# A change to a kernel

A Trainium2 kernel in raw Bass. Each change is traced through the code before it is run; then its result is given, and at the end why.

## The inputs

From the reference program:

~~~python
kernel_name = 'mk_recurrent_d1_jaxref_r4_8a5df0'
~~~

The reference program's inputs, by name, type and shape:

~~~text
L0_attn_hidden_states: float32 [8, 512, 512]
L0_attn_Wqkv_w: float32 [4096, 512]
L0_attn_Wqkv_b: float32 [4096]
L0_attn_lambda_q1: float32 [128]
L0_attn_lambda_k1: float32 [128]
L0_attn_lambda_q2: float32 [128]
L0_attn_lambda_k2: float32 [128]
L0_attn_subln_w: float32 [256]
L0_attn_out_w: float32 [512, 2048]
L0_attn_out_b: float32 [512]
L0_ffn_weight: float32 [512, 512]
L0_ffn_bias: float32 [512]
~~~

## The kernel

This version passes the check below. Parts that the changes do not touch are left out, as marked.

~~~python
import math
from collections import namedtuple
from contextlib import ExitStack
import concourse.bass as bass
from concourse import mybir
F32 = mybir.dt.float32
F16 = mybir.dt.float16
BF16 = mybir.dt.bfloat16
I32 = mybir.dt.int32
ALU = mybir.AluOpType
ACT = mybir.ActivationFunctionType
AX = mybir.AxisListType
MAX_REDUCE = bass.bass_isa.ReduceOp.max
P = 128
B, S, HID = 8, 512, 512
NT = S // P
NC = HID // P
G = 4
CH = 4096
D = 128
E = 2 * D
QC, KC, VC = 0, 16, 24
OC = 16
STEPS = 8
NS = G * STEPS
# ... lines 26 to 28 left out
HID_ROOT = math.sqrt(HID) * 1.001
EXP_MASK = 0x7F800000
X_SCALE = 16.0
# ... lines 32 to 35 left out
AHEAD = 3
PH = 4 - AHEAD
# ... lines 38 to 40 left out
QUANT_AT = {(s + ds, slot): [(k + a, op) for a, op in ops] for s, k in ((1, 0), (3, 2)) for ds, slot, ops in (
    (0, "maxima", [(0, 0), (0, 1), (0, 2), (0, 3)]),
    (0, "projected", [(0, 4), (0, 5), (1, 0), (1, 1), (1, 2), (1, 3)]),
    (1, "projected", [(1, 4), (1, 5)]))}
# ... lines 45 to 47 left out
W_STEP = STEPS
PROJ_AT = (0, 0, 1, 2, 3, 4, 6, 7)
PROJ = [("k", 0), ("k", 1), ("q", 0), ("q", 1), ("q", 2), ("q", 3), ("v", 0), ("v", 1)]
LAST_PIECES = [[(0, 1), (1, 2), (2, 3), (3, 4), (4, 6), (6, 9), (9, 12), (12, 16)], [(0, 16)]]
LAST_STEP = 3 * STEPS - 2
def schedule(has_prev, has_next):
    steps = [[] for _ in range(NS)]
    for g in (1, 2, 3):
        at = PROJ_AT if g < 3 else (0, 0, 1, 1, 2, 3, 3, 4)
        for s, (kind, j) in zip(at, PROJ):
            steps[(g - 1) * STEPS + s].append((kind, g, j))
    for k in range(NT):
# ... lines 60 to 74 stand in the diff
        pieces = [(k, p) for k in range(NT - 2) for p in range(len(LAST_PIECES[k]))]
# ... lines 76 to 85 stand in the diff
        for step in steps:
            row = []
# ... lines 88 to 109 stand in the diff
                return f.n
    raise KeyError((kind, b, g, j))
WB = 2 * NC * G
# ... lines 113 to 120 stand in the diff
            order.append(("fill", i))
            i += 1
    return order + [("fill", m) for m in range(i, len(PROLOGUE))] + [("scores", 0)] + [("o", n) for n in range(OB)] \
        + [("ahead", 0)]
def build(nc, x_d, wqkv_d, bqkv_d, lq1_d, lk1_d, lq2_d, lk2_d, sub_d, ow_d, ob_d, fw_d, fb_d, out_d):
# ... lines 126 to 128 left out
    with ctx:
        def sb(name, shape, dt):
            return ctx.enter_context(nc.sbuf_tensor(name, shape, dt))
        def sem(name):
            return ctx.enter_context(nc.semaphore(name))
        wqkv = sb("wqkv", [P, 2, NC, CH], F16)
        wout = sb("wout", [P, 2, OC, HID], F16)
        wffn = sb("wffn", [P, NC, HID], BF16)
        xT = sb("xT", [P, 2, NC, S], F16)
        heads = sb("heads", [P, 8192], F32)
        qkv = sb("qkv", [P, 8192], F32)
        oT = heads[:].bitcast(F16).rearrange("p (c s t) -> p c s t", s=2, c=OC)
        qkv16 = qkv[:].bitcast(F16).rearrange("p (u n) -> p u n", u=2)
# ... lines 142 to 144 left out
        xin = sb("xin", [P, NT, HID], F32)
        aq = sb("aq", [P, NT, HID], BF16)
        aqT = sb("aqT", [P, NC, P], BF16)
        gate = sb("gate", [P, NT, HID], F32)
        pp = sb("pp", [P, S], F32)
        ph = sb("ph", [P, PH, 2 * S], F16)
        pT = sb("pT", [P, AHEAD, 2 * NT, P], F16)
        on = sb("on", [P, 2, 2, 2, P], F16)
        junk = sb("junk", [P, E], BF16)
        v32 = sb("v32", [P, 2, E], F32)
# ... lines 155 to 161 stand in the diff
        fbias = sb("fbias", [P, HID], F32)
# ... lines 163 to 168 stand in the diff
        amax = sb("amax", [P, G, 8], F32)
        scl = sb("scl", [P, G, 8], F32)
        bsc = sb("bsc", [P, G, 8], F32)
        ssc = sb("ssc", [P, 16], F32)
        small = sb("small", [P, 64], F32)
# ... lines 174 to 197 left out
        ps = ctx.enter_context(nc.psum_tensor("ps", [P, 8, 512], F32))
        fbank = [ps[:, 0, :], ps[:, 1, :]]
# ... lines 200 to 209 left out
        res_free = sem("res_free")
        consts = sem("consts")
# ... lines 212 to 230 left out
        pT_done = [sem(f"pT_done{u}") for u in range(AHEAD)]
# ... lines 232 to 239 left out
        fill_done = sem("fill_done")
        fill_hi = sem("fill_hi")
        fill_free = sem("fill_free")
# ... lines 243 to 247 left out
        gated = sem("gated")
        summed = sem("summed")
        stat1 = sem("stat1")
        stat2 = sem("stat2")
        veps = sem("veps")
# ... lines 253 to 258 stand in the diff
        round_done = sem("round_done")
        q_done = sem("q_done")
        block = ctx.enter_context(nc.Block())
        def wait(eng, s, value):
            if isinstance(value, int) and value <= 0:
                return
            eng.wait_ge(s, value)
        def slot(kind, n):
# ... lines 267 to 281 left out
        def _(sp):
            sp.dma_start(bnat[0:32, :], bqkv_d.rearrange("(c p) -> c p", p=P)).then_inc(ld_small, 16)
            sp.dma_start(bnat[32:34, :], sub_d.rearrange("(c p) -> c p", p=P)).then_inc(ld_small, 16)
            def load_w(n):
                c = tile_chunk(n)
                sp.dma_start(slot("w", n), wqkv_d[c * P:(c + 2) * P, :].rearrange("(a p) h -> p a h", p=P))\
                  .then_inc(ld_w[n], 16)
            sp.dma_start(xin[:], x_v[0]).then_inc(ld_x, 16)
            for n, v in enumerate((lq1_d, lk1_d, lq2_d, lk2_d)):
                sp.dma_start(lam4[:, n * D:(n + 1) * D], v.partition_broadcast(P)).then_inc(ld_lam, 16)
            for n in range(4):
                load_w(n)
            sp.dma_start(vbias[:].rearrange("p g e -> p (g e)"),
# ... lines 295 to 300 stand in the diff
            for n in range(8):
                sp.wait_ge(su_sq, n // 4 + 2)
                sp.wait_ge(su_pe, 2 * (n + 5))
                nb, half = n // 2, n % 2
                sp.dma_start(slot("o", n), ow_d[nb * P:(nb + 1) * P, half * 1024:(half + 1) * 1024]
                             .rearrange("p (a n) -> p a n", a=2)).then_inc(ld_ow[n], 16)
            def transpose_p(n):
                w = place(n)[3]
                wait(sp, ph_lo, n + 1)
                wait(sp, pv_done, n - AHEAD + 1)
                sp.dma_start_transpose(pT[:, n % AHEAD, 0:2 * w // P, :], ph[:, n % PH, 0:2 * w])\
                  .then_inc(pT_done[n % AHEAD], 16)
            def transpose_o(n):
                b, g, r, _ = place(n)
                i, h = r // 2, r % 2
                wait(sp, on_lo, n + 1)
                if b and g == 0:
                    sp.wait_ge(fill_done, fill_of("out", b, 0, i) + 1)
                c = 4 * g + 2 * h
                sp.dma_start_transpose(oT[:, c:c + 2, :, i * P:(i + 1) * P].rearrange("p c s t -> p (c s) t"),
                                       on[:, h].rearrange("p c s t -> p (c s t)")).then_inc(oT_done[h], 16)
            def residual(b, k):
                sp.dma_start(xres[:], x_v[b, :, k, :]).then_inc(ld_res, 16)
            def store(b, k):
                sp.wait_ge(summed, b * NT + k + 1)
                sp.dma_start(out_v[b, :, k, :], res[:]).then_inc(res_free, 16)
            for n in range(AHEAD - 1):
                transpose_p(n)
            for n in range(NSTEPS):
                b, s = n // NS, n % NS
                if n + AHEAD - 1 < NSTEPS:
                    transpose_p(n + AHEAD - 1)
                if n == NSTEPS - 1:
                    store(b, 0)
                    residual(b, 1)
                if n:
                    transpose_o(n - 1)
# ... lines 338 to 346 stand in the diff
                    if s < 9:
                        residual(b - 1, (s - 1) // 2)
                if b == B - 1 and s == LAST_STEP:
                    residual(b, 0)
            transpose_o(NSTEPS - 1)
            for k in range(1, NT):
                if k > 1:
                    residual(B - 1, k)
                store(B - 1, k)
            sp.wait_ge(res_free, 16 + 16 * B * NT)
        @block.tensor
        def _(pe):
            mm, tr = nc.tensor.matmul, nc.tensor.transpose
            def split3(out, pairs, start=True, stop=True):
                n = len(pairs)
                for j, ((ah, al), (bh, bl)) in enumerate(pairs):
                    mm(out, ah, bh, start=start and j == 0, stop=False)
                    mm(out, ah, bl, start=False, stop=False)
                    last = mm(out, al, bh, start=False, stop=stop and j == n - 1)
# ... lines 366 to 373 stand in the diff
                    last = split3(bank, [((wqkv[:, 0, a, ch], wqkv[:, 1, a, ch]), (xT[:, 0, a, :], xT[:, 1, a, :]))
                                         for a in range(NC)])
                elif kind == "v":
                    c = chunk_of(kind, g, 0)
                    ch = slice(c * P, (c + 2) * P)
                    for half in range(2):
                        tok = slice((2 * j + half) * P, (2 * j + half + 1) * P)
# ... lines 381 to 393 stand in the diff
                else:
                    tok = slice(j * P, (j + 1) * P)
                    pairs = [((oT[:, c, 0, tok], oT[:, c, 1, tok]), (wout[:, 0, c, :], wout[:, 1, c, :]))
                             for c in range(OC)]
                    first, end = LAST_PIECES[j][g] if kind == "last" else (0, OC)
                    heads_in = f.out // NT * (G * NT) + j + 1
                    if first < OC - 4:
                        for h in range(2):
                            pe.wait_ge(oT_done[h], 16 * (heads_in + (G - 2) * NT))
                        last = split3(bank, pairs[first:min(end, OC - 4)], start=first == 0, stop=False)
                    if end == OC:
                        for h in range(2):
                            pe.wait_ge(oT_done[h], 16 * (heads_in + (G - 1) * NT))
                        last = split3(bank, pairs[OC - 4:], start=False)
                last.then_inc(fill_done, 1)
            def scores(n):
                b, g, r, w = place(n)
                i, h = r // 2, r % 2
                if r < 2 and n >= 2:
                    pe.wait_ge(fill_free, fill_of("q", b, g, 2 * h + 1) + 1)
                wait(pe, ph_lo, n - 1)
                for m in range(2):
                    q, k = qT[g % 2], kT[g % 2]
                    tok = slice(i * P, w)
                    out = sc_ps[n % 2][:, m, 0:w]
                    qh, ql = q[:, 0, 2 * h + m, tok], q[:, 1, 2 * h + m, tok]
                    mm(out, qh, k[:, 0, m, 0:w], start=True, stop=False)
                    mm(out, qh, k[:, 1, m, 0:w], start=False, stop=False)
                    last = mm(out, ql, k[:, 0, m, 0:w], start=False, stop=True)
                last.then_inc(scores_done, 1)
            def attend(n):
                b, g, r, w = place(n)
                i, u, t = r // 2, n % 2, n % AHEAD
                if r in (0, 4):
                    pe.wait_ge(v_lo, 8 * b + 2 * g + (1 if r == 0 else 2))
                pe.wait_ge(pT_done[t], 16 * (n // AHEAD + 1))
                wait(pe, on_lo, n - 1)
# ... lines 431 to 446 stand in the diff
                if kind == "scores":
                    pe.wait_ge(fill_free, len(PROLOGUE) - 4)
                    scores(0)
                    continue
                if kind == "ahead":
                    pe.wait_ge(su_free, WB + OB)
                    pe.wait_ge(fill_free, len(PROLOGUE) - 2)
                    for a in range(1, AHEAD):
# ... lines 455 to 458 left out
                wait(pe, su_free, m - (SETUP_BANKS - 1))
                for c in range(4):
                    last = tr(setup_bank(m)[:, c * P:(c + 1) * P], slot(kind, n // 2)[:, n % 2, c * P:(c + 1) * P], ident[:])
                last.then_inc(su_pe, 1)
            for n in range(NSTEPS):
                b, s = n // NS, n % NS
# ... lines 465 to 480 stand in the diff
                fill(f)
        @block.scalar
        def _(act):
            run = nc.scalar.activation
            act.wait_ge(su_req, 1)
            run(lamv[:, 2:4], lamv[:, 0:2], ACT.Exp).then_inc(su_exp, 1)
            def square(n):
                t, a = n // 2, n % 2
                act.wait_ge(ld_w[t], 16)
                c, col = tile_chunk(t) + a, 2 * (t % 4) + a
                ins = run(wqkv[:, 0, :, c * P:(c + 1) * P], slot("w", t)[:, a, :].rearrange("p (a n) -> p a n", a=NC),
                          ACT.Square, accum_out=amax[:, t // 4, col:col + 1])
                if n % 8 == 7:
                    ins.then_inc(su_sq, 1)
            def w_high(n):
# ... lines 496 to 499 left out
                run(wqkv[:, 0, :, c * P:(c + 1) * P], setup_bank(n).rearrange("p (a n) -> p a n", a=NC),
                    ACT.Copy, scale=scl[:, t // 4, col:col + 1]).then_inc(su_hi, 1)
            def o_square(t):
                act.wait_ge(ld_ow[t], 16)
                nb, c0 = t // 2, t % 2 * 8
                ins = run(wout[:, 0, c0:c0 + 8, nb * P:(nb + 1) * P],
                          slot("o", t).rearrange("p a (c n) -> p (a c) n", n=P), ACT.Square,
# ... lines 507 to 509 left out
            def o_high(n):
                act.wait_ge(su_scale, G + 1)
                act.wait_ge(su_pe, WB + n + 1)
                nb, c0 = n // 4, n % 4 * 4
                v = setup_bank(WB + n).rearrange("p (c e n) -> p e c n", c=2, e=2)
                w = wout[:, 0, c0:c0 + 4, nb * P:(nb + 1) * P].rearrange("p (c e) n -> p e c n", e=2)
                for e in range(2):
                    last = run(w[:, e], v[:, e], ACT.Copy, scale=subs[:, e:e + 1])
# ... lines 518 to 532 stand in the diff
                elif kind == "ffn":
                    act.wait_ge(fill_free, n + 1)
                    wait(act, gate_done, f.gate)
                    wait(act, v_lo, f.v)
                    run(t2, gate[:, j, :], ACT.Tanh, scale=0.5).then_inc(tanh_done, 1)
            def exps(n):
                u, w = n % 2, place(n)[3]
                wait(act, eps_done, n - 5)
                for a, m in enumerate((1, 0)):
                    act.wait_ge(max_done, 2 * n + a + 1)
                    sc = sc_ps[u][:, m, 0:w]
                    if m == 0:
                        wait(act, comb_done, n)
                    run(sc if m else pp[:, 0:w], sc, ACT.Exp, bias=ebias[:, u, m:m + 1], scale=-1.0,
                        accum_out=psum_l[:, n % 6, m:m + 1]).then_inc(exp_done, 1)
            def p_hi(n):
                u, w = n % 2, place(n)[3]
                act.wait_ge(comb_done, n + 1)
                if n >= PH:
                    act.wait_ge(pT_done[(n - PH) % AHEAD], 16 * ((n - PH) // AHEAD + 1))
                run(ph[:, n % PH, 0:w], sc_ps[u][:, 1, 0:w], ACT.Copy, scale=sigma).then_inc(ph_hi, 1)
            def square_o(n):
                act.wait_ge(pv_done, n + 1)
                run(junk[:], o_ps[n % 2], ACT.Square, scale=SQ_SCALE, accum_out=sumsq[:, n % 2:n % 2 + 1])\
                    .then_inc(sq_done, 1)
            def normalised(n):
                h = n % 2
                act.wait_ge(norm_done, n + 1)
# ... lines 561 to 567 stand in the diff
                    fill(FIRST[n])
                elif kind == "w":
                    if n >= WB - 8:
                        o_square(n - (WB - 8))
                    elif n % 8 < 4:
                        for a in range(2):
                            square(n // 8 * 8 + 8 + 2 * (n % 8) + a)
                    w_high(n)
                elif kind == "scores":
                    exps(0)
                elif kind == "ahead":
                    for a in range(1, AHEAD):
                        p_hi(a - 1)
                        exps(a)
                else:
                    o_high(n)
            def layer_norm(k, n):
                act.wait_ge(centred, n + 1)
                run(xin[:, k, :], xin[:, k, :], ACT.Identity, scale=rstd[:, n % NT, 1:2], bias=rstd[:, n % NT, 2:3])\
# ... lines 587 to 596 stand in the diff
                    exps(n + AHEAD)
                for f in PLAN[n]:
# ... lines 599 to 604 stand in the diff
        def _(dve):
            ts, tt, stt = nc.vector.tensor_scalar, nc.vector.tensor_tensor, nc.vector.scalar_tensor_tensor
            links = [0]
            def link(ins):
# ... lines 609 to 611 left out
            def power_scale(out, value, power, done=None):
                link(ts(value, value, 2.0 ** -30, None, ALU.max))
                link(ts(value.bitcast(I32), value.bitcast(I32), EXP_MASK, None, ALU.bitwise_and))
                last = ts(out.bitcast(I32), value.bitcast(I32), -1.0, float((254 + power) << 23), ALU.mult, ALU.add)
                if done is not None:
                    last.then_inc(done, 1)
                    last = nc.vector.memset(apart, 0.0)
                link(last)
            def quantise(op, src, q1, q2, out, n):
# ... lines 621 to 625 left out
                if op == 0:
                    wait(dve, round_done, n)
                    ts(q1.bitcast(I32), src.bitcast(I32), EXP_MASK, None, ALU.bitwise_and).then_inc(q_link, 1)
                elif op == 1:
                    nc.vector.tensor_reduce(out=am[:, 0, :], in_=blk(src), axis=AX.X, op=ALU.max,
                                            apply_absolute_value=True).then_inc(q_link, 1)
                elif op == 2:
                    wait(dve, q_link, base + 2)
                    ts(bits[:, 1, :], bits[:, 0, :], EXP_MASK, None, ALU.bitwise_and).then_inc(q_link, 1)
                    wait(dve, q_link, base + 3)
                    ts(bits[:, 2, :], bits[:, 1, :], float(ROUND - (2 << 23)), None, ALU.add).then_inc(q_link, 1)
                elif op == 3:
                    wait(dve, q_link, base + 4)
                    stt(out=blk(q1.bitcast(I32)), in0=blk(q1.bitcast(I32)), scalar=float(ROUND),
                        in1=wide(bits[:, 2, :]), op0=ALU.add, op1=ALU.max).then_inc(step_done, 1)
                elif op == 4:
                    wait(dve, round_done, n + 1)
                    stt(out=blk(q2), in0=wide(am[:, 1, :]), scalar=1.5, in1=blk(q2), op0=ALU.mult,
                        op1=ALU.min).then_inc(q_link, 1)
                else:
                    wait(dve, q_link, base + 5)
                    stt(out=blk(out), in0=wide(am[:, 1, :]), scalar=-1.5, in1=blk(q2), op0=ALU.mult,
                        op1=ALU.max).then_inc(q_done, 1)
            dve.wait_ge(su_bT, 1)
            link(nc.vector.tensor_copy(bT, ps[:, 7, 0:34]))
            for c0, c1, col in ((KC, 8, 0), (QC, 16, 2), (VC, 8, 6)):
                last = nc.vector.tensor_copy(bgrp[:, :, col:col + c1 // G],
                                             bT[:, c0:c0 + c1].rearrange("p (g c) -> p g c", g=G))
            link(last)
            link(stt(out=babs, in0=bgrp, scalar=-1.0, in1=bgrp, op0=ALU.mult, op1=ALU.max))
            def scales(g):
# ... lines 657 to 661 left out
                ts(bsc[:, g, :], bgrp[:, g, :], X_SCALE, None, ALU.mult)
                s4 = ssc[:, 4 * g:4 * g + 4]
                for m in range(4):
                    tt(s4[:, m:m + 1], scl[:, g, 2 + m:3 + m], scl[:, g, m % 2:m % 2 + 1], ALU.mult)
                ts(vbias[:, g, :], vbias[:, g, :], scl[:, g, 6:7], X_SCALE, ALU.mult, ALU.mult)
# ... lines 667 to 672 left out
            def w_low(n):
# ... lines 674 to 676 left out
                stt(out=wqkv[:, 1, :, c * P:(c + 1) * P], in0=setup_bank(n).rearrange("p (a n) -> p a n", a=NC),
                    scalar=scl[:, t // 4, col:col + 1], in1=wqkv[:, 0, :, c * P:(c + 1) * P],
                    op0=ALU.mult, op1=ALU.subtract).then_inc(su_free, 1)
            def o_bound():
                dve.wait_ge(su_sq, G + 1)
# ... lines 682 to 684 left out
            def o_scales():
                dve.wait_ge(su_red, G + 1)
                link(tt(otmp[:, 4:5], otmp[:, 2:3], otmp[:, 3:4], ALU.mult))
                power_scale(otmp[:, 5:6], otmp[:, 4:5], 14)
                ts(subs, bT[:, 32:34], otmp[:, 5:6], 1.0 - LAMBDA_INIT, ALU.mult, ALU.mult).then_inc(su_scale, 1)
                link(nc.vector.reciprocal(otmp[:, 6:7], otmp[:, 5:6]))
                ts(obias[:], obias[:], 0.5, None, ALU.mult)
                link(ts(cout, otmp[:, 6:7], 0.5 / ON_SCALE, None, ALU.mult))
            def o_low(n):
# ... lines 694 to 698 left out
                for e in range(2):
                    last = stt(out=w[1][:, e], in0=v[:, e], scalar=subs[:, e:e + 1], in1=w[0][:, e],
                               op0=ALU.mult, op1=ALU.subtract)
                last.then_inc(su_free, 1)
            dve.wait_ge(ld_lam, 64)
            for m in range(2):
                last = tt(lam2[:, m * D:(m + 1) * D], lam4[:, 2 * m * D:(2 * m + 1) * D],
                          lam4[:, (2 * m + 1) * D:(2 * m + 2) * D], ALU.mult)
            link(last)
            nc.vector.tensor_reduce(out=lamv[:, 0:2], in_=lam2[:, 0:2 * D].rearrange("p (m d) -> p m d", m=2),
                                    axis=AX.X, op=ALU.add).then_inc(su_req, 1)
            def lambdas():
                dve.wait_ge(su_exp, 1)
                link(tt(lamv[:, 4:5], lamv[:, 2:3], lamv[:, 3:4], ALU.subtract))
                link(ts(lamv[:, 5:6], lamv[:, 4:5], LAMBDA_INIT, None, ALU.add))
                link(ts(neglam, lamv[:, 5:6], -1.0, None, ALU.mult))
                link(tt(lamv[:, 6:7], lamv[:, 5:6], neglam, ALU.max))
                link(ts(lamv[:, 7:8], lamv[:, 6:7], float(S), 1.0, ALU.mult, ALU.add))
                power_scale(sigma, lamv[:, 7:8], 14)
            def layer_norm(k, n, loaded):
                wait(dve, xn_done, n - NT + 1)
                if k == 0:
                    wait(dve, ld_x, loaded)
                nc.vector.bn_stats(stats[:, n % NT, :], xin[:, k, :]).then_inc(stat1, 1)
                wait(dve, stat1, n + 1)
                nc.vector.memset(apart, 0.0)
                nc.vector.bn_aggr(mv[:, n % NT, :], stats[:, n % NT, :]).then_inc(stat2, 1)
            def quantise_x(b, k, op):
                if (k, op) == (0, 0):
                    wait(dve, v_lo, STEPS * b + 2)
                    wait(dve, gate_done, b * NT)
                quantise(op, xin[:, k, :], t2 if b else res[:], xin[:, k, :], aq[:, k, :], b * NT + k + (NT if b else 0))
            def quantise_w(k, op):
                if (k, op) == (0, 0):
                    dve.wait_ge(ld_fw, 16)
# ... lines 734 to 765 stand in the diff
                    tt(gate[:, j, :], bank, fbias[:], ALU.add).then_inc(fill_free, 1)
                elif kind == "last" and LAST_PIECES[j][g][1] < OC:
                    dve.wait_ge(fill_done, n + 1)
                    nc.vector.memset(apart, 0.0).then_inc(fill_free, 1)
                else:
                    dve.wait_ge(fill_done, n + 1)
                    dve.wait_ge(res_free, 16 * (f.out + 1))
                    stt(out=res[:], in0=bank, scalar=cout, in1=obias[:], op0=ALU.mult, op1=ALU.add)\
                        .then_inc(fill_free, 1)
            def maxima(n, m):
                b, g, r, w = place(n)
                u = n % 2
                dve.wait_ge(scores_done, n + 1)
                c = 4 * g + 2 * (r % 2) + m
                sc = sc_ps[u][:, m, 0:w]
                nc.vector.tensor_tensor_reduce(sc, sc, mask[:, S - w:S], ssc[:, c:c + 1], BIG, ALU.add, ALU.min,
                                               ebias[:, u, m:m + 1]).then_inc(max_done, 1)
            def combine(n):
                u, w = n % 2, place(n)[3]
                dve.wait_ge(coef_done, n + 1)
                stt(out=sc_ps[u][:, 1, 0:w], in0=sc_ps[u][:, 1, 0:w], scalar=coef[:, u:u + 1], in1=pp[:, 0:w],
                    op0=ALU.mult, op1=ALU.add).then_inc(comb_done, 1)
            def p_lo(n):
                u, w = n % 2, place(n)[3]
                dve.wait_ge(ph_hi, n + 1)
                stt(out=ph[:, n % PH, w:2 * w], in0=sc_ps[u][:, 1, 0:w], scalar=sigma, in1=ph[:, n % PH, 0:w],
                    op0=ALU.mult, op1=ALU.subtract).then_inc(ph_lo, 1)
            def normalised_lo(n):
                h = n % 2
                dve.wait_ge(on_hi, n + 1)
                stt(out=on[:, h, :, 1, :], in0=o_ps[h].rearrange("p (c t) -> p c t", c=2),
                    scalar=norm[:, n % 6, 1:2], in1=on[:, h, :, 0, :], op0=ALU.mult, op1=ALU.subtract)\
                    .then_inc(on_lo, 1)
            for k in range(NT):
                layer_norm(k, k, 16)
                if k == 0:
                    lambdas()
# ... lines 803 to 808 stand in the diff
                if kind == "fill":
                    fill(FIRST[n])
                    if n == len(PROLOGUE) - 2:
                        o_bound()
                elif kind == "scores":
                    maxima(0, 1)
                    maxima(0, 0)
                elif kind == "ahead":
                    for a in range(1, AHEAD):
                        combine(a - 1)
                        maxima(a, 1)
                        p_lo(a - 1)
                        maxima(a, 0)
                elif kind == "w":
                    if n % 8 == 0:
                        scales(n // 8)
                    w_low(n)
                else:
                    if n == 0:
                        o_scales()
                    o_low(n)
# ... lines 830 to 849 stand in the diff
                    normalised_lo(n - 1)
                for f in PLAN[n]:
# ... lines 852 to 871 stand in the diff
                                    base=0, pattern=[[-1, P]], channel_multiplier=1).then_inc(consts, 1)
# ... lines 873 to 879 stand in the diff
                wait(pool, q_added, n + 1)
                pt(q2, q2, q1, ALU.subtract).then_inc(round_done, 1)
            def root(n):
                m, r = mv[:, n % NT, :], rstd[:, n % NT, :]
                wait(pool, stat2, n + 1)
                pt(r[:, 0:1], m[:, 1:2], eps, ALU.add).then_inc(veps, 1)
                wait(pool, veps, n + 1)
                pt(r[:, 1:2], r[:, 0:1], minushalf, ALU.pow).then_inc(rstd_done, 1)
                wait(pool, rstd_done, n + 1)
                nc.gpsimd.tensor_scalar(r[:, 2:3], m[:, 0:1], r[:, 1:2], minusone, ALU.mult, ALU.mult).then_inc(centred, 1)
# ... lines 890 to 894 left out
            def bounds(g):
# ... lines 896 to 899 left out
                link(pt(b, b, root_hid.broadcast_to([P, 8]), ALU.mult))
# ... lines 901 to 905 left out
            for g in range(1, G):
                bounds(g)
            def round_x(b, k):
                round_off(xin[:, k, :], t2 if b else res[:], xin[:, k, :], b * NT + k + (NT if b else 0))
            def v_low(g, j, nv):
                pool.wait_ge(v_hi, nv + 1)
                pt(vv[g % 2][:, 1, 2 * j:2 * j + 2, :], v32[:], vv[g % 2][:, 0, 2 * j:2 * j + 2, :],
                   ALU.subtract).then_inc(v_lo, 1)
# ... lines 914 to 918 left out
            def gating(f):
                pool.wait_ge(tanh_done, f.gate + 1)
                pt(t2, t2, one.broadcast_to([P, HID]), ALU.add).then_inc(tanh_one, 1)
                pool.wait_ge(tanh_one, f.gate + 1)
                pt(gate[:, f.j, :], t2, gate[:, f.j, :], ALU.mult).then_inc(gate_done, 1)
            def finish(f):
                pool.wait_ge(fill_free, f.n + 1)
                pt(res[:], res[:], gate[:, f.j, :], ALU.mult).then_inc(gated, 1)
                pool.wait_ge(gated, f.out + 1)
                pool.wait_ge(ld_res, (f.out + 1) * 16)
                pt(res[:], res[:], xres[:], ALU.add).then_inc(summed, 1)
            def eps_of(n):
# ... lines 931 to 935 left out
                nc.gpsimd.tensor_scalar(coef[:, n % 2:n % 2 + 1], recip[:], l1, neglam, ALU.mult, ALU.mult)\
                  .then_inc(coef_done, 1)
                wait(pool, on_lo, n - 5)
                nc.gpsimd.tensor_scalar(nr[:, 0:1], l1, l1, eg[:, g:g + 1], ALU.mult, ALU.mult).then_inc(eps_done, 1)
# ... lines 940 to 977 left out
def kernel(**inputs):
# ... lines 979 to 984 left out
    for name in _INS:
        a = _np.ascontiguousarray(inputs[name])
        arrays[f"in_{name}"] = a
        args.append(nc.dram_tensor(f"in_{name}", a.shape, _mybir.dt.from_np(a.dtype), kind="ExternalInput").ap())
    args.append(nc.dram_tensor("out_x", (B, S, HID), F32, kind="ExternalOutput").ap())
# ... lines 990 to 992 left out
~~~

## The check

Each version is built for the chip and then run in the instruction-level simulator with its race detector on. The run must end, and the outputs must be finite and agree with the reference within bounds. A version can fail by a data race, a semaphore race, a deadlock, NaN or inf, wrong values, a read of memory that it has not written, or a refusal by the build. The simulator fills memory that was never written with NaN and refuses most reads of bytes that still belong to an earlier tile. The race detector takes semaphore waits and drains, with what follows from them, as order. Queue order serves between TensorE's matmuls and transposes, except in the row-tile case below; on another engine it does not order a compute instruction's write after an earlier compute instruction's read, whatever the distance. It also counts as data races, when nothing orders them, two engines on one PSUM bank and 32-partition quadrant, reads included; two matmuls from different row tiles of one tiling mode into one bank and quadrant; and two Pool instructions in which different Q7 cores both read or both write the same 16 partitions, the cores being counted from each operand's start partition. A wait on an engine's compute instruction covers its earlier compute instructions. Most reads of SBUF or PSUM bytes last written under another tensor's name are refused, padding included.

## Change 1, to the kernel above

~~~diff
--- before.py
+++ after.py
@@ -60,15 +60,9 @@
         if has_prev:
             steps[2 * k + 1].append(("out", 0, k))
         first = FFN_STEP + k if has_next else LAST_STEP + 2 * k
-        steps[first].append(("aT", 0, k))
         steps[first + 1].append(("ffn", 0, k))
-    if not has_prev:
-        for k in range(NT):
-            steps[W_STEP + 2 + k].insert(0, ("wT", 0, k))
     if has_next:
         last = 3 * STEPS
-        for k in range(NT):
-            steps[last - NT + k].append(("xT", 0, k))
         for s, (kind, j) in zip(PROJ_AT, PROJ):
             steps[last + s].append((kind, 0, j))
     else:
@@ -76,10 +70,13 @@
         for s, (k, p) in enumerate(pieces):
             steps[LAST_STEP + s].insert(0, ("last", p, k))
     return steps
-PROLOGUE = [("xT", 0, k) for k in range(NT)] + [(kind, 0, j) for kind, j in PROJ]
-Fill = namedtuple("Fill", "kind g j n hi v ffn gate out")
+PROLOGUE = [(kind, 0, j) for kind, j in PROJ]
+X_SPLIT = {16: 0, 18: 1, 21: 2, 22: 3}
+X_TURN = {21: (0, 1), 22: (2,), 23: (3,)}
+Fill = namedtuple("Fill", "kind g j n hi v ffn gate out bank prev")
 def plan():
     n = hi = v = ffn = 0
+    used, held, bank = [-1, -1], None, 1
     rows = []
     for b in range(-1, B):
         steps = schedule(b > 0, b < B - 1) if b >= 0 else [PROLOGUE]
@@ -88,22 +85,32 @@
             for kind, g, j in step:
                 gate = 4 * b + j
                 out = 4 * b + (j if kind == "last" else j - NT)
-                row.append(Fill(kind, g, j, n, hi, v, ffn, gate, out))
+                bank = held if kind == "last" and g else 1 - (bank if held is None else held)
+                row.append(Fill(kind, g, j, n, hi, v, ffn, gate, out, bank, used[bank]))
+                if kind == "last":
+                    held = bank if LAST_PIECES[j][g][1] < OC else None
+                used[bank] = n
                 n += 1
-                hi += kind in ("q", "k", "xT")
+                hi += kind in ("q", "k")
                 v += kind == "v"
                 ffn += kind == "ffn"
             rows.append(row)
-    return rows[0], rows[1:], n
-FIRST, PLAN, FILLS = plan()
+    end = []
+    for k in (NT - 2, NT - 1):
+        bank = 1 - bank
+        end.append(Fill("out", 0, k, n, 0, 0, 0, 0, (B - 1) * NT + k, bank, used[bank]))
+        used[bank] = n
+        n += 1
+    return rows[0], rows[1:], end
+FIRST, PLAN, END = plan()
+LAST_FFN = [-1] + [f.n for row in PLAN for f in row if f.kind == "ffn"]
 assert len(FIRST) % 2 == 0
-END = [Fill("out", 0, k, FILLS + k - (NT - 2), 0, 0, 0, 0, (B - 1) * NT + k) for k in (NT - 2, NT - 1)]
 NSTEPS = B * NS
 def place(n):
     return n // NS, n % NS // STEPS, n % STEPS, (n % STEPS // 2 + 1) * P
 def fill_of(kind, b, g, j):
     rows = [FIRST, *PLAN]
-    lo = max(0, b * NS + 1 - (NS // 4 if g == 0 and kind in ("q", "k", "v", "xT") else 0) - (NT if kind == "xT" else 0))
+    lo = max(0, b * NS + 1 - (NS // 4 if g == 0 and kind in ("q", "k", "v") else 0))
     for row in rows[lo:lo + NS + NS // 4]:
         for f in row:
             if (f.kind, f.g, f.j) == (kind, g, j):
@@ -113,8 +120,8 @@
 OB = OC * HID // 512
 SETUP_BANKS = 4
 def setup_order():
-    order = [("w", n) for n in range(8)] + [("fill", i) for i in range(NT)]
-    i = NT
+    order = [("w", n) for n in range(8)]
+    i = 0
     for n in range(8, WB):
         order.append(("w", n))
         if n % 3 == 2 and n >= 14:
@@ -155,7 +162,6 @@
         res = sb("res", [P, HID], F32)
         xres = sb("xres", [P, HID], F32)
         ident = sb("ident", [P, P], F32)
-        identb = sb("identb", [P, P], BF16)
         mask = sb("mask", [P, S], BF16)
         vbias = sb("vbias", [P, G, E], F32)
         obias = sb("obias", [P, HID], F32)
@@ -163,6 +169,7 @@
         bnat = v32[0:34, 0, 0:P]
         lam4, lam2 = pp, v32[:, 1, :]
         t2 = v32[:].rearrange("p a e -> p (a e)")
+        xh = [t[:].bitcast(F16).rearrange("p (s h) -> p s h", s=2) for t in (res, xres)]
         spare = pT[:, 1, :, :].rearrange("p c t -> p (c t)").bitcast(F32)
         bT = spare[:, 0:34]
         babs, bgrp, bound = [spare[:, 64 + 32 * t:96 + 32 * t].rearrange("p (g c) -> p g c", g=G) for t in range(3)]
@@ -253,6 +260,11 @@
         rstd_done = sem("rstd_done")
         centred = sem("centred")
         xn_done = sem("xn_done")
+        xh_hi = sem("xh_hi")
+        xh_lo = sem("xh_lo")
+        xT_done = [sem(f"xT_done{u}") for u in range(2)]
+        aT_done = sem("aT_done")
+        wT_done = sem("wT_done")
         q_link = sem("q_link")
         step_done = sem("step_done")
         q_added = sem("q_added")
@@ -295,6 +307,13 @@
                          bqkv_d[VC * P:CH].partition_broadcast(P)).then_inc(ld_bias, 16)
             sp.dma_start(obias[:], ob_d.partition_broadcast(P)).then_inc(ld_bias, 16)
             sp.dma_start(fbias[:], fb_d.partition_broadcast(P)).then_inc(ld_bias, 16)
+            def transpose_x(n):
+                k = n % NT
+                sp.wait_ge(xh_lo, n + 1)
+                sp.dma_start_transpose(xT[:, :, :, k * P:(k + 1) * P].rearrange("p s a t -> p (s a) t"),
+                                       xh[n % 2].rearrange("p s h -> p (s h)")).then_inc(xT_done[n % 2], 16)
+            for k in range(NT):
+                transpose_x(k)
             for n in range(4, 16):
                 load_w(n)
             sp.dma_start(gate[:], fw_d.rearrange("(k p) h -> p k h", p=P)).then_inc(ld_fw, 16)
@@ -338,9 +357,23 @@
                 if s == X_STEP and b + 1 < B:
                     sp.wait_ge(q_done, b * NT + 2 * NT if b else NT)
                     sp.dma_start(xin[:], x_v[b + 1]).then_inc(ld_x, 16)
+                if b == 0 and W_STEP < s <= W_STEP + NT:
+                    k = s - W_STEP - 1
+                    sp.wait_ge(q_done, NT + k + 1)
+                    sp.dma_start_transpose(wffn[:, :, k * P:(k + 1) * P], gate[:, k, :].bitcast(BF16)[:, 0:HID])\
+                      .then_inc(wT_done, 16)
+                for k in X_TURN.get(s, ()) if b + 1 < B else ():
+                    if k == 0:
+                        sp.wait_ge(fill_done, fill_of("v", b, G - 1, 1) + 1)
+                    transpose_x((b + 1) * NT + k)
+                for f in PLAN[n + 1] if n + 1 < NSTEPS else ():
+                    if f.kind == "ffn":
+                        sp.wait_ge(q_done, b * NT + (NT if b else 0) + f.j + 1)
+                        wait(sp, fill_done, LAST_FFN[f.gate] + 1)
+                        sp.dma_start_transpose(aqT[:], aq[:, f.j, :]).then_inc(aT_done, 16)
                 if s == 0 and b:
-                    if b == 1:
-                        sp.wait_ge(q_done, 2 * NT)
+                    for u in range(2):
+                        sp.wait_ge(xT_done[u], 16 * (b + 1) * NT // 2)
                     residual(b - 1, 0)
                 if b and s in (3, 5, 7, 9):
                     store(b - 1, (s - 3) // 2)
@@ -366,8 +399,8 @@
                 return last
             def fill(f):
                 kind, g, j = f.kind, f.g, f.j
-                wait(pe, fill_free, f.n - 1)
-                bank = fbank[f.n % 2]
+                wait(pe, fill_free, f.prev + 1)
+                bank = fbank[f.bank]
                 if kind in ("q", "k"):
                     c = chunk_of(kind, g, j)
                     ch = slice(c * P, (c + 1) * P)
@@ -381,13 +414,6 @@
                         last = split3(bank[:, half * E:(half + 1) * E],
                                       [((xT[:, 0, a, tok], xT[:, 1, a, tok]), (wqkv[:, 0, a, ch], wqkv[:, 1, a, ch]))
                                        for a in range(NC)])
-                elif kind == "xT":
-                    for a in range(NC):
-                        last = tr(bank[:, a * P:(a + 1) * P], xin[:, j, a * P:(a + 1) * P], ident[:])
-                elif kind in ("aT", "wT"):
-                    src = aq[:, j, :] if kind == "aT" else gate[:, j, :].bitcast(BF16)
-                    for a in range(NC):
-                        last = tr(bank.bitcast(BF16)[:, a * P:(a + 1) * P], src[:, a * P:(a + 1) * P], identb[:])
                 elif kind == "ffn":
                     for a in range(NC):
                         last = mm(bank, aqT[:, a, :], wffn[:, a, :], start=a == 0, stop=a == NC - 1)
@@ -431,16 +457,15 @@
                 v = vv[g % 2]
                 split3(o_ps[u], [((pT[:, t, k, :], pT[:, t, i + 1 + k, :]), (v[:, 0, k, :], v[:, 1, k, :]))
                                  for k in range(i + 1)]).then_inc(pv_done, 1)
-            pe.wait_ge(consts, 12)
+            pe.wait_ge(consts, 10)
             pe.wait_ge(ld_small, 32)
             tr(ps[:, 7, 0:34], bnat, ident[0:34, 0:34]).then_inc(su_bT, 1)
             pe.wait_ge(su_link, 1)
             for kind, n in setup_order():
                 if kind == "fill":
-                    if n < NT:
-                        pe.wait_ge(xn_done, n + 1)
-                    elif n == NT:
-                        pe.wait_ge(fill_free, NT)
+                    if n == 0:
+                        for u in range(2):
+                            pe.wait_ge(xT_done[u], 16 * NT // 2)
                         pe.wait_ge(su_free, 8)
                     fill(FIRST[n])
                     continue
@@ -465,16 +490,12 @@
                 if n + AHEAD < NSTEPS:
                     scores(n + AHEAD)
                 for f in PLAN[n]:
-                    if f.kind == "xT":
-                        pe.wait_ge(xn_done, (b + 1) * NT + f.j + 1)
-                    elif f.kind == "k" and f.g == 0 and f.j == 0:
-                        pe.wait_ge(fill_free, fill_of("xT", b + 1, 0, NT - 1) + 1)
-                    elif f.kind == "aT":
-                        pe.wait_ge(q_done, b * NT + (NT if b else 0) + f.j + 1)
-                    elif f.kind == "wT":
-                        pe.wait_ge(q_done, NT + f.j + 1)
+                    if f.kind == "k" and f.g == 0 and f.j == 0:
+                        for u in range(2):
+                            pe.wait_ge(xT_done[u], 16 * (b + 2) * NT // 2)
                     elif f.kind == "ffn":
-                        pe.wait_ge(fill_free, fill_of("aT", b, 0, f.j) + 1)
+                        pe.wait_ge(wT_done, 16 * NT)
+                        pe.wait_ge(aT_done, 16 * (f.gate + 1))
                     fill(f)
                 attend(n)
             for f in END:
@@ -518,15 +539,11 @@
                 last.then_inc(su_hi, 1)
             def fill(f):
                 kind, g, j, n = f.kind, f.g, f.j, f.n
-                bank = fbank[n % 2]
+                bank = fbank[f.bank]
                 if kind in ("q", "k"):
                     act.wait_ge(fill_done, n + 1)
                     run(dst(kind, g, j, 0), bank, ACT.Identity, bias=bsc[:, g, scol(kind, g, j):scol(kind, g, j) + 1])\
                         .then_inc(fill_hi, 1)
-                elif kind == "xT":
-                    act.wait_ge(fill_done, n + 1)
-                    run(xT[:, 0, :, j * P:(j + 1) * P], bank.rearrange("p (a n) -> p a n", a=NC),
-                        ACT.Copy, scale=X_SCALE).then_inc(fill_hi, 1)
                 elif kind == "v":
                     act.wait_ge(fill_free, n + 1)
                     run(vv[g % 2][:, 0, 2 * j:2 * j + 2, :], v32[:], ACT.Copy).then_inc(v_hi, 1)
@@ -561,7 +578,19 @@
                 wait(act, oT_done[h], 16 * (n // 2))
                 run(on[:, h, :, 0, :], o_ps[h].rearrange("p (c t) -> p c t", c=2), ACT.Copy,
                     scale=norm[:, n % 6, 1:2]).then_inc(on_hi, 1)
-            for n in range(8):
+            def x_hi(n):
+                act.wait_ge(xn_done, n + 1)
+                if n >= 2:
+                    act.wait_ge(xT_done[n % 2], 16 * (n // 2))
+                if n % NT == 0 and n:
+                    act.wait_ge(res_free, 16 + 16 * (n - NT))
+                    act.wait_ge(q_done, 2 * NT)
+                run(xh[n % 2][:, 0, :], xin[:, n % NT, :], ACT.Copy, scale=X_SCALE).then_inc(xh_hi, 1)
+            for n in range(4):
+                square(n)
+            for k in range(NT):
+                x_hi(k)
+            for n in range(4, 8):
                 square(n)
             for kind, n in setup_order():
                 if kind == "fill":
@@ -587,10 +616,13 @@
                     .then_inc(xn_done, 1)
             for n in range(NSTEPS):
                 b, s = n // NS, n % NS
-                if n:
+                late = n and any(f.kind == "out" for f in PLAN[n - 1])
+                if n and not late:
                     square_o(n - 1)
                 if n + AHEAD - 1 < NSTEPS:
                     p_hi(n + AHEAD - 1)
+                if late:
+                    square_o(n - 1)
                 if n:
                     normalised(n - 1)
                 if n + AHEAD < NSTEPS:
@@ -599,6 +631,8 @@
                     fill(f)
                 for k in NORM_AT.get(s, ()) if b + 1 < B else ():
                     layer_norm(k, (b + 1) * NT + k)
+                if s in X_SPLIT and b + 1 < B:
+                    x_hi((b + 1) * NT + X_SPLIT[s])
             square_o(NSTEPS - 1)
             normalised(NSTEPS - 1)
         @block.vector
@@ -734,32 +768,18 @@
                 quantise(op, gate[:, k, :], res[:], xres[:], gate[:, k, :].bitcast(BF16)[:, 0:HID], NT + k)
             def fill(f):
                 kind, g, j, n = f.kind, f.g, f.j, f.n
-                bank = fbank[n % 2]
+                bank = fbank[f.bank]
                 if kind in ("q", "k"):
                     dve.wait_ge(fill_hi, f.hi + 1)
                     c = scol(kind, g, j)
                     stt(out=dst(kind, g, j, 1), in0=bank, scalar=bsc[:, g, c:c + 1], in1=dst(kind, g, j, 0),
                         op0=ALU.add, op1=ALU.subtract).then_inc(fill_free, 1)
-                elif kind == "xT":
-                    dve.wait_ge(fill_hi, f.hi + 1)
-                    tok = slice(j * P, (j + 1) * P)
-                    stt(out=xT[:, 1, :, tok], in0=bank.rearrange("p (a n) -> p a n", a=NC), scalar=X_SCALE,
-                        in1=xT[:, 0, :, tok], op0=ALU.mult, op1=ALU.subtract).then_inc(fill_free, 1)
                 elif kind == "v":
                     dve.wait_ge(fill_done, n + 1)
                     wait(dve, v_lo, f.v)
                     wait(dve, gate_done, f.ffn)
                     tt(v32[:], bank.rearrange("p (a e) -> p a e", a=2),
                        vbias[:, g, :].unsqueeze(1).broadcast_to([P, 2, E]), ALU.add).then_inc(fill_free, 1)
-                elif kind == "aT":
-                    dve.wait_ge(fill_done, n + 1)
-                    nc.vector.tensor_copy(aqT[:].rearrange("p a n -> p (a n)"), bank.bitcast(BF16)[:, 0:HID])\
-                        .then_inc(fill_free, 1)
-                elif kind == "wT":
-                    dve.wait_ge(fill_done, n + 1)
-                    nc.vector.tensor_copy(wffn[:, :, j * P:(j + 1) * P],
-                                          bank.bitcast(BF16)[:, 0:HID].rearrange("p (a n) -> p a n", a=NC))\
-                        .then_inc(fill_free, 1)
                 elif kind == "ffn":
                     dve.wait_ge(fill_done, n + 1)
                     wait(dve, gated, f.gate - NT + 1)
@@ -803,6 +823,12 @@
                 dve.wait_ge(rstd_done, k + 1)
                 ts(xin[:, k, :], xin[:, k, :], mv[:, k, 0:1], rstd[:, k, 1:2], ALU.subtract, ALU.mult)\
                     .then_inc(xn_done, 1)
+            def x_lo(n):
+                dve.wait_ge(xh_hi, n + 1)
+                stt(out=xh[n % 2][:, 1, :], in0=xin[:, n % NT, :], scalar=X_SCALE, in1=xh[n % 2][:, 0, :],
+                    op0=ALU.mult, op1=ALU.subtract).then_inc(xh_lo, 1)
+            for k in range(NT):
+                x_lo(k)
             dve.wait_ge(ld_bias, 48)
             dve.wait_ge(res_free, 16)
             for kind, n in setup_order():
@@ -830,20 +856,25 @@
             def prepare(b, s, slot):
                 for k, op in QUANT_AT.get((s, slot), ()):
                     quantise_x(b, k, op)
-                if b == 0 and W_STEP <= s < W_STEP + NT and slot != "projected":
+                if b == 0 and W_STEP <= s < W_STEP + NT:
                     for op in range(4) if slot == "maxima" else range(4, QUANT):
                         quantise_w(s - W_STEP, op)
                 for k in NORM_AT.get(s, ()) if slot == "projected" and b + 1 < B else ():
                     layer_norm(k, (b + 1) * NT + k, (b + 2) * 16)
             for n in range(NSTEPS):
                 b, s = n // NS, n % NS
+                late = [f for f in PLAN[n - 1] if f.kind == "out"] if n else []
                 if n + AHEAD - 1 < NSTEPS:
                     combine(n + AHEAD - 1)
-                if n + AHEAD < NSTEPS:
+                if n + AHEAD < NSTEPS and not late:
                     maxima(n + AHEAD, 1)
                 if n + AHEAD - 1 < NSTEPS:
                     p_lo(n + AHEAD - 1)
+                for f in late:
+                    fill(f)
                 if n + AHEAD < NSTEPS:
+                    if late:
+                        maxima(n + AHEAD, 1)
                     maxima(n + AHEAD, 0)
                 prepare(b, s, "maxima")
                 if n:
@@ -852,20 +883,18 @@
                     if f.kind != "out":
                         fill(f)
                 prepare(b, s, "projected")
-                for f in PLAN[n]:
-                    if f.kind == "out":
-                        fill(f)
-                prepare(b, s, "end")
+                if s in X_SPLIT and b + 1 < B:
+                    x_lo((b + 1) * NT + X_SPLIT[s])
             normalised_lo(NSTEPS - 1)
             for f in END:
                 fill(f)
         @block.gpsimd
         def _(pool):
             pt = nc.gpsimd.tensor_tensor
-            for m in (ident, identb, mask):
+            for m in (ident, mask):
                 nc.gpsimd.memset(m[:], 0.0).then_inc(consts, 1)
-            pool.wait_ge(consts, 3)
-            for m in (ident, identb):
+            pool.wait_ge(consts, 2)
+            for m in (ident,):
                 nc.gpsimd.affine_select(out=m[:], in_=m[:], compare_op=ALU.not_equal, fill=1.0, base=0,
                                         pattern=[[-1, P]], channel_multiplier=1).then_inc(consts, 1)
             nc.gpsimd.affine_select(out=mask[:, S - P:S], in_=mask[:, S - P:S], compare_op=ALU.is_ge, fill=MASKED,
@@ -873,7 +902,7 @@
             for v, value in ((eps, EPS), (minushalf, -0.5), (half, 0.5), (root_hid, HID_ROOT), (one, 1.0), (minusone, -1.0)):
                 nc.gpsimd.memset(v, value).then_inc(consts, 1)
             nc.gpsimd.memset(res[:], 0.0).then_inc(res_free, 16)
-            pool.wait_ge(consts, 12)
+            pool.wait_ge(consts, 10)
             def round_off(src, q1, q2, n):
                 wait(pool, step_done, n + 1)
                 pt(q2, src, q1, ALU.add).then_inc(q_added, 1)
~~~

### Trace

1. Hunks in order.
- Schedule: drops the `xT`, `aT` and `wT` fills.
- `plan()`: adds `bank` and `prev` to `Fill`; adds `LAST_FFN`; rebuilds `END`.
- `setup_order` starts its fills at 0.
- `identb` is removed. `xh` becomes an F16 view of `res` and `xres`.
- Five semaphore names are added: `xh_hi`, `xh_lo`, `xT_done[2]`, `aT_done`, `wT_done`.
- SP: `transpose_x`, the weight and `aqT` transposes, and a new wait before `residual`.
- PE: banks by `f.bank`, waits by `f.prev`, transposing fills removed, `consts` 12 to 10.
- ACT: `x_hi`, and `square_o` moved on `late` steps.
- DVE: `x_lo`, "out" fills moved one step later, weight quantise ops 4 and 5 moved to "projected".
- Pool: one memset and one affine_select fewer.

2. Constants. Two memsets, one affine_select on `ident`, one on `mask` and six value memsets give 10. Both `wait_ge(consts, 10)` match, and the inner wait of 2 follows exactly two increments.

3. Prologue indices. `PROLOGUE` has 8 entries. Insertions come at n=14,17,20,23,26,29, so fills 0 to 5, then 6 and 7. "scores" waits `fill_free` 4: k0, k1, q0, q1. "ahead" waits 6: all q. `f.hi` counts only q and k, as ACT now increments `fill_hi`. These close.

4. Banks. Fills alternate starting with bank 0, `prev=-1` twice, then `prev=n-2`. In the last batch, "last" piece 0 sets `held`. Pieces 1 to 7 reuse it with `prev` equal to the preceding piece. Each ffn between them takes `1-held`. The partial piece's DVE branch still increments `fill_free`, so PE's `fill_free >= prev+1` is met. Piece 7 ends at OC and clears `held`. Accumulation is undisturbed, because no other fill enters the held bank.

5. Do `fill_free` increments stay in n order now that "out" is late? "out" sits at s=1,3,5,7 after the projections of its row, and step n+1 runs `for f in late` before its own fills. With batch b≥1, s=7 gives v then out; v is filled at 7, out at 8, before row 8. The ffn rows follow `FFN_STEP`, whose line is left out. Nothing printed places one after an "out" in the same row.

6. New transposes' shapes. `xh[u]` is [128, 1024] F16, and the target is [128, 8, 128] with s and a mergeable (2048 = 4*512). Block s*4+a lands at `xT[:, s, a, tok]`, which is hi then lo. `wffn` and `aqT` take [128, 512] BF16 into [128, 4, 128]. The Trainium skill's DMA page asks for 2-byte data, an SBUF target and HWDGE, and makes two transposing streams dangerous; all of these come from SP, one stream.

7. Prologue `xh`. Pool's memset of `res` precedes `root`. DVE waits `rstd_done`, then increments `xn_done`; ACT waits on that, so the memset is ordered. x_hi(2) waits `xT_done[0] >= 16` and x_hi(3) waits `xT_done[1] >= 16`. PE waits 32 on each. Quantise then overwrites `res`: DVE waits `v_lo >= 2`, which follows v fills that PE issued after those waits. Ordered.

8. Could the prologue deadlock? ACT needs only `ld_w[0]` and `ld_w[1]` for squares 0 to 3, both loaded before SP's waits. x_hi(0) needs DVE's norm, hence Pool's `root(0)`. If Pool ran `bounds(0)`, which depends on squares 4 to 7, before `root`, this would be a cycle. The lines with that order are left out, so no cycle can be shown.

9. Batch 0 to 1. At s=16 x_hi(4) waits `res_free >= 16` and `q_done >= 8`, so weight quantise (steps 8 to 11) is off `res` and `xres`. For n=8 it waits 80: the initial 16 plus four stores. Each store waited `summed`, which covers Pool's read of `xres`. For n=28 it waits 16+16*24, six batches of stores. Exact.

10. Steps 21 to 23. SP at 21 waits the `v` fill of g=3, j=1 (step 20), the last reader of `xT`, then issues k=0 and 1. x_hi for k=2 at 21 waits transpose 0. SP's earlier waits at 21 are `ph_lo` for n+2 and `on_lo` for n-1, both made by DVE earlier in step 21 than `x_lo`, and `pv_done` from PE's `attend(n-1)`. SP issues k=2 at 22 and k=3 at 23, and PE waits at 24 for 16*(b+2)*2. No cycle. `NORM_AT` is left out; x_hi needs each norm no later than its own step.

11. Reuse of `xh` bytes afterwards. Residual into `xres` at s=0 waits 16*(b+1)*2 on each semaphore; for b=1 that is 64 = four transposes each. DVE's "out" write to `res` waits `fill_done`, after PE's `xT_done` wait. The reads of `xin` by ACT reach DVE through `xh_hi`, and Pool through `step_done`. Covered.

12. `aT` and `wT`. SP waits `q_done` for the row, then `fill_done >= LAST_FFN[gate]+1`; gate 0 skips it, gate 1 waits for ffn 0, gate 31 for ffn 30. PE waits 16*(gate+1), so only one increment group is open at a time. `wT_done` is waited only at its total, 64. The sources are `q_done` 5 to 8 at SP steps 9 to 12. DVE's later write of `gate` follows `fill_done` of an ffn that waited 64, so the transpose's read is finished. The next batch's write of `aq` is behind the same chain.

13. Late "out" and Pool. `finish` waits `fill_free` of the out, now in DVE step n+1 after `combine(n+3)` and `p_lo(n+3)`. That combine needs Pool's coefficient for n+3. ACT issues its exps for n+3 in step n, and p_hi(n+3) comes before `normalised(n)`. A cycle would require Pool to run `finish` before that coefficient in its step; the loop is left out. Printed engines form no cycle. Out k=1 at s=4 needs store 0, at SP s=3, whose `summed` follows DVE s=2. Closed.

14. Moving quantise ops 4 and 5 keeps `q_link` and `q_done` order; batch 0 has no "out" between the two positions. `square_o` after `p_hi` touches separate buffers.

15. Weighing. No printed line gives a race, a wrong count or a wrong value. The riskiest new access is x_hi writing `res` and `xres` through `xh`, closed by `act.wait_ge(res_free, 16 + 16 * (n - NT))`, `q_done` and `xT_done`. The remaining risk is a deadlock through Pool's unprinted order. The forecast is a pass.

Verdict before the run: it passes the check (chance of passing: 77 in 100).

### Result

The version passed the check.

## Why change 1 passed

A near version deadlocked:

~~~text
DeadlockException: Deadlock detected!
simulate(): machine quiescent with 54 timeline(s) still parked — deadlock:
  core 0 I-12876: parked on SemWait { wait: SyncWait { sync_type: semaphore, id: 148, ant_name: Some("comb_done"), wait_mode: sem_ge_imm, wait_value: Some(13), wait_reg: None }, receive_overhead_ns: 4 }
  core 0 I-163: parked on SemWait { wait: SyncWait { sync_type: semaphore, id: 160, ant_name: Some("on_lo"), wait_mode: sem_ge_imm, wait_value: Some(9), wait_reg: None }, receive_overhead_ns: 0 }
[cut]
~~~

From that version to this one (the hunks that bear on the fault; 6 others are left out):

~~~diff
--- before.py
+++ after.py
@@ -847,5 +857,5 @@
                 for k, op in QUANT_AT.get((s, slot), ()):
                     quantise_x(b, k, op)
-                if b == 0 and W_STEP <= s < W_STEP + NT and slot != "projected":
+                if b == 0 and W_STEP <= s < W_STEP + NT:
                     for op in range(4) if slot == "maxima" else range(4, QUANT):
                         quantise_w(s - W_STEP, op)
~~~

The easiest break is the weight quantise in DVE's `prepare`. The rule comes from the code: it is called only with "maxima" and "projected", and ops 4 and 5 must run in one of them. `if b == 0 and W_STEP <= s < W_STEP + NT:` lets both through, so each weight block runs all six ops before the next starts.

The near version still had `and slot != "projected"`. No "end" call was left, so ops 4 and 5 never ran: op 4's `q_link` and op 5's `q_done` increments were missing. At step 8 DVE ran ops 0 to 3 of block 0. At step 9 it ran `combine(11)`, then reached block 1, where op 2 waits `q_link` for `base + 2`. That is the likely parking place: `base` is set in left-out lines and the printed message has no `q_link` wait.

The message fits. `normalised_lo(8)` was never reached, so `on_lo` stayed at 8 under the wait for 9, which likely is SP's `transpose_o(8)`. `combine(12)` was never reached, so `comb_done` stayed at 12 under the wait for 13, likely ACT's `p_hi(12)`. Had DVE gone on, SP's `sp.wait_ge(q_done, NT + k + 1)` for 5 could not have been met by a weight block either (not run).

On a chip. No chip run of this version is shown, and a pass in the simulator leaves that open.

The trace in hindsight. The forecast was right. Step 14 decided the place where the near version hung, though briefly: it checks the order of ops 4 and 5 but does not spell out that both increments depend on the "projected" call. Step 12 takes `q_done` 5 to 8 as given, and step 14 supports it. Steps 5, 8, 10 and 13 leaned on left-out lines (`FFN_STEP`, Pool's order around `bounds(0)`, `NORM_AT`, Pool's step loop). The pass settles for the simulator that none of them closes a cycle. Step 15 named the `xh` reuse as riskiest; its waits, 16, 80 and 400 for n = 4, 8 and 28, recount correctly.

To carry over. When a change removes a call that selects work by a slot name, list every operation that slot selected and confirm that a remaining call still runs it, since its semaphore increments vanish with it.
